# A change to a kernel

A Trainium2 kernel in raw Bass. Each change is traced through the code before it is run; then its result is given, and at the end why.

## The inputs

From the reference program:

~~~python
kernel_name = 'mk_decoder_preln_d1_seqx_r2_241b6b'
~~~

The reference program's inputs, by name, type and shape:

~~~text
x: float32 [8, 224, 512]
ctx_1024: float32 [8, 750, 512]
L0_attn_mask: int32 [2, 1024]
L0_attn_q_w: float32 [512, 512]
L0_attn_q_b: float32 [512]
L0_attn_k_w: float32 [512, 512]
L0_attn_k_b: float32 [512]
L0_attn_v_w: float32 [512, 512]
L0_attn_v_b: float32 [512]
L0_attn_out_w: float32 [512, 512]
L0_attn_out_b: float32 [512]
L0_xattn_Wq: float32 [512, 512]
L0_xattn_bq: float32 [512]
L0_xattn_Wkv: float32 [512, 1024]
L0_xattn_bkv: float32 [1024]
L0_xattn_Wo: float32 [512, 512]
L0_xattn_bo: float32 [512]
L0_ffn_Wr: float32 [8, 512]
L0_ffn_br: float32 [8]
L0_ffn_Wl1: float32 [8, 512, 2048]
L0_ffn_bl1: float32 [8, 2048]
L0_ffn_Wl2: float32 [8, 1024, 512]
L0_ffn_bl2: float32 [8, 512]
L0_ffn_biases_N: float32 [8]
~~~

## The kernel

This version passes the check below. Parts that the changes do not touch are left out, as marked.

~~~python
from contextlib import ExitStack
import numpy as np
import concourse.bass as bass
from concourse import mybir
F32 = mybir.dt.float32
F32R = mybir.dt.float32r
I32 = mybir.dt.int32
U32 = mybir.dt.uint32
ALU = mybir.AluOpType
ACT = mybir.ActivationFunctionType
AX = mybir.AxisListType
P = 128
BANK = 512
B, S, D = 8, 224, 512
CTX = 750
KT = D // P
HEADS, DH = 16, 32
GROUPS = HEADS // 4
QR = S // 2
CR = CTX // 6
TOK = B * S
# ... lines 22 to 25 left out
DMA = 16
# ... lines 27 to 40 left out
class Core:
    def __init__(self, nc, sems, clears=False):
        self.nc = nc
        self.stack = ExitStack()
        self.lasting = sems
        self.sems = sems.semaphores
# ... lines 47 to 50 left out
    def __exit__(self, *a):
        if self.clears:
            self.nc.clear_and_free_semaphores(self.sems)
# ... lines 54 to 56 left out
    def sb(self, name, shape, dt=F32):
        return self.stack.enter_context(self.nc.sbuf_tensor(name, shape, dt))
    def bank(self, name):
        return self.stack.enter_context(self.nc.psum_tensor(name, [P, BANK], F32))
    def sem(self, name):
        self.sems.append(self.nc.alloc_semaphore(name=name))
        return self.sems[-1]
EXPERTS, HID = 8, 1024
TILES = TOK // QR
# ... lines 66 to 78 left out
def opening_phase(nc, sems, *, x, ctx, weights, biases, q, k, v, middle, w_raw, xh, k_lin_out, k_hot_out, q_rows_out, first_qk, first_ctx, first_max, ident):
# ... lines 80 to 85 left out
    ROWS = 4 * HEADS
# ... lines 87 to 94 left out
    behind = {("wq", 0, 0): [("wq", 2)], ("wq", 0, 1): [("wq", 3), ("wk", 0)], ("wq", 0, 2): [("wk", 1)], ("wq", 0, 3): [("wk", 2)],
              ("wk", 0, 0): [("wk", 3)], ("wk", 0, 1): [("wv", 0), ("wv", 1)], ("wk", 0, 2): [("wv", 2)], ("wk", 0, 3): [("wv", 3)],
              **{("wq", 1, m): [("wo", m)] for m in range(KT)}}
# ... lines 98 to 101 left out
    for ch in range(CHUNKS):
# ... lines 103 to 105 left out
        for t in range(TT):
            note(prod_at, "wv", ch, t)
            if ch + 1 < CHUNKS:
                note(turn_at, "h", ch + 1, t)
            for hh in scores_at(ch, t):
                note(prod_at, "first", hh)
    with Core(nc, sems) as c:
        grid_and_q = c.sb("z_grid", [ROWS + 4, CTX])
        lin_and_hot = c.sb("z_k_lin", [ROWS + 4, CTX])
        grid, q_rows = grid_and_q[0:ROWS, :], grid_and_q[ROWS:ROWS + 4, 0:S]
        k_lin, k_hot = lin_and_hot[0:ROWS, :], lin_and_hot[ROWS:ROWS + 4, :]
# ... lines 117 to 123 left out
        for n in ("wk", "wv", "wo", "wq"):
            key = n if n == "wo" else "m_" + n
# ... lines 126 to 142 left out
        w_loaded = {n: c.sem(f"p_{n}_loaded") for n in raw_at}
# ... lines 144 to 183 left out
        with nc.Block() as block:
            @block.sync
            def _(sp):
                def load_w(n):
                    source = weights[n] if n in names or n == "wo" else weights[n].rearrange("(k p) n -> p k n", p=P)
                    sp.dma_start(w_raw[:, raw_at[n], :, :], source).then_inc(w_loaded[n], DMA)
# ... lines 190 to 195 left out
                def store_v(ch, t):
                    sp.wait_ge(o_free, prod_at["wv", ch, t] + 1)
# ... lines 198 to 200 left out
                def load_first():
# ... lines 202 to 204 left out
                    for r, (q_part, k_part) in enumerate(zip(QUERY_PARTS, KEY_PARTS)):
                        rows = slice(DH * r, DH * r + DH)
                        for tile, dram, part in ((first_qk[0], q, q_part), (first_qk[1], k, k_part)):
                            sp.dma_start(as_f32(tile[rows, :, :]), dram[0, part, :, 0:S].rearrange("(h p) t -> p h t", p=DH)).then_inc(first_loaded, DMA)
# ... lines 209 to 211 left out
                sp.dma_start(w_raw[:, raw_at["wq"], 0:1, :], weights["wq"][:, 0:1, :]).then_inc(w_first_loaded, DMA)
                sp.dma_start(w_raw[:, raw_at["wq"], 1:KT, :], weights["wq"][:, 1:KT, :]).then_inc(w_loaded["wq"], DMA)
                load_w("wk")
                for j, n in enumerate(("wq", "wk", "m_wk", "m_wq")):
                    sp.dma_start(b_raw[:, j, :], biases[n].rearrange("(m p) -> p m", p=P),
                                 allow_slow_non_contiguous=True).then_inc(bias_loaded, DMA)
                sp.dma_start(v_bias[:, :], biases["wv"].partition_broadcast(P)).then_inc(bias_loaded, DMA)
# ... lines 219 to 233 left out
            def _(pool):
# ... lines 235 to 239 left out
                def load_w_behind(n, old):
                    pool.wait_ge(w_ready[old], KT)
                    pool.sem_inc(turn, 1)
                    source = weights[n] if n in names or n == "wo" else weights[n].rearrange("(k p) n -> p k n", p=P)
                    pool.dma_start(w_raw[:, raw_at[n], :, :], source).then_inc(w_loaded[n], DMA)
# ... lines 245 to 249 left out
                pool.wait_ge(w_loaded["wk"], DMA)
                pool.sem_inc(turn, 1)
                load_x(1)
                load_w_behind("wv", "wq")
                for at, n, key, sign in KEY_RUNS:
                    then(pool.iota(grid[:, at:at + n], pattern=[[sign, n]], base=sign * (key - SHIFT), channel_multiplier=0, allow_small_or_imprecise_dtypes=True))
                    then(pool.memset(k_lin[:, at:at + n], -float(sign)))
# ... lines 257 to 262 left out
                then(pool.iota(q_rows[:, :], pattern=[[1, S]], base=0, channel_multiplier=0, allow_small_or_imprecise_dtypes=True))
                then(pool.affine_select(out=q_rows[:, :], in_=q_rows[:, :], compare_op=ALU.is_ge, fill=1.0, base=1, pattern=[[0, S]], channel_multiplier=-1))
                for hh in range(4):
                    pool.dma_start(q_rows_out[:, hh, :], q_rows[:, :]).then_inc(qrows_stored, DMA)
                load_w_behind("wo", "wk")
                then(pool.memset(k_hot[:, :], 0.0))
                for hh in range(4):
                    for fill in (1.0, 0.0):
                        then(pool.affine_select(out=k_hot[:, :], in_=k_hot[:, :], compare_op=ALU.not_equal, fill=fill, base=-hh,
                                                pattern=[[0, CTX]], channel_multiplier=1))
                        if fill:
                            pool.dma_start(k_hot_out[:, hh, :], k_hot[:, :]).then_inc(krows_stored, DMA)
                            pool.wait_ge(krows_stored, (hh + 1) * DMA)
                    if hh == 0:
                        load_w_behind("m_wk", "wv")
# ... lines 278 to 280 left out
                pool.wait_ge(o_free, prod_at["wv", 1, TT - 1] + 1)
                load_w_behind("m_wv", "wo")
                pool.wait_ge(o_free, prod_at["wv", 2, 0] + 1)
                load_w_behind("m_wq", "m_wk")
                pool.wait_ge(o_free, prod_at["wv", 2, TT - 1] + 1)
                pool.sem_inc(turn, 1)
                pool.dma_start(c_in[:, :, :], ctx[0]).then_inc(ctx_loaded, DMA)
# ... lines 288 to 293 left out
            def _(pe):
# ... lines 295 to 312 left out
                def keep_clock(n):
                    for i in range(n):
                        pe.transpose(o_bank[OB - 1][:, P * (i % KT):P * (i % KT) + P], ident[:, :], ident[:, :])
                def turn_first():
                    for t in range(TT):
# ... lines 318 to 323 left out
                        for kk in range(KT):
                            last = pe.transpose(t_bank[kk][:, QR * t:QR * t + QR], xh[:, 0, t, P * kk:P * kk + P], ident[0:QR, 0:QR])
                            if t == TT - 1:
                                last.then_inc(t_ready, 1)
                def turn_h(ch, kk):
                    bank = bank_for_turn("h", ch, kk)
                    for t in range(TT):
                        if kk == 0:
                            pe.wait_ge(h_ready, h_count(ch, t))
                        last = pe.transpose(bank[:, QR * t:QR * t + QR], xh[:, ch % 2, t, P * kk:P * kk + P], ident[0:QR, 0:QR])
                    last.then_inc(t_ready, 1)
                def project(n, ch, m):
# ... lines 336 to 344 left out
                    if n == "wv":
# ... lines 346 to 354 left out
                def first_scores(hh):
                    bank = bank_for_products("first", hh)
                    if hh == 0:
                        pe.wait_ge(first_loaded, 6 * DMA)
                    rows = slice(0, 3 * DH)
                    for t in range(2):
                        last = pe.matmul(bank[0:QR, S * t:S * t + S], first_qk[0][rows, hh, QR * t:QR * t + QR], first_qk[1][rows, hh, :],
                                         start=(t == 0), stop=True, skip_group_check=True)
                    last.then_inc(o_ready, 1)
                for ch in range(CHUNKS):
# ... lines 365 to 367 left out
                    for t in range(TT):
                        project("wv", ch, t)
# ... lines 370 to 375 left out
                for _ in range(8):
                    pe.matmul(o_bank[n % OB][:, :], w_hi["wv"][:, 0, 0:P], w_hi["wv"][:, 0, :], start=True, stop=True)
            @block.scalar
            def _(act):
# ... lines 380 to 383 left out
                def weight_hi(n, part):
                    if (n, part) == ("wq", 0):
                        act.wait_ge(w_first_loaded, DMA)
                    else:
                        act.wait_ge(w_loaded[n], DMA)
                    raw, scale = w_raw[:, raw_at[n], part, :], QSCALE if n in ("wq", "m_wq") else 1.0
# ... lines 390 to 444 left out
            def _(dve):
# ... lines 446 to 454 left out
                def weight_lo(n, part):
                    dve.wait_ge(whi_ready[n], part + 1)
                    dve.scalar_tensor_tensor(w_lo[n][:, part, :], w_raw[:, raw_at[n], part, :], QSCALE if n in ("wq", "m_wq") else 1.0, as_f32(w_hi[n][:, part, :]),
# ... lines 458 to 504 left out
                def key_rows(part):
# ... lines 506 to 511 left out
                    elif part == 1:
# ... lines 513 to 515 left out
                        row_then(dve.tensor_scalar(k_lin[:, :], k_lin[:, :], no_key[:, :], slopes[:, :], ALU.mult, ALU.mult))
                    elif part == 2:
                        row_then(dve.tensor_scalar(grid[:, :], grid[:, :], has_key[:, :], slopes[:, :], ALU.mult, ALU.mult))
                    elif part == 3:
                        row_then(dve.tensor_tensor(k_lin[:, :], k_lin[:, :], grid[:, :], ALU.add))
                    else:
                        row_then(dve.tensor_copy(k_rows, k_lin[:, :]))
                        row_then(dve.scalar_tensor_tensor(k_rows, grid[:, :], is_lo[:, :], k_lin[:, :], ALU.mult, ALU.add))
                def value_rows(ch, t):
                    u, at = prod_at["wv", ch, t], TT * ch + t
# ... lines 526 to 529 left out
                def first_maximum(hh):
                    u = prod_at["first", hh]
# ... lines 532 to 570 left out
def constants(nc, sems, ident):
    cleared = sems.enter_context(nc.semaphore("const_cleared"))
    with nc.Block() as block:
        @block.gpsimd
        def _(pool):
            pool.memset(ident[:, :], 0.0).then_inc(cleared, 1)
            pool.wait_ge(cleared, 1)
            pool.affine_select(out=ident[:, :], in_=ident[:, :], compare_op=ALU.not_equal, fill=1.0,
                               base=0, pattern=[[-1, P]], channel_multiplier=1)
def step_parts(first):
    rows = 3 * DH + 4
    return (first[0:rows, 0:4 * S].rearrange("p (h t) -> p h t", h=4),
            first[0:rows, 4 * S:8 * S].rearrange("p (h t) -> p h t", h=4))
def chunk_parts(second):
    n = KT * 4 * CR
    return (second[:, 0:n].rearrange("p (k n) -> p k n", k=KT), second[:, n:2 * n].rearrange("p (k n) -> p k n", k=KT))
def first_parts(first):
# ... lines 588 to 594 stand in the diff
    CU = KT + CT
    UNITS = CHUNKS * CU
    LATE = 5
    unit_begin = [3 * s - max(0, s - (STEPS - LATE)) for s in range(STEPS + 1)]
    assert unit_begin[STEPS] == UNITS - LATE and GROUPS == 4
# ... lines 600 to 608 left out
    w_hi, w_lo, c_in, b_col = middle
# ... lines 610 to 628 left out
    for s in range(STEPS):
        for hh in range(4):
            if unit_at(s, hh) is not None:
                note(prod_at, "ctx", *unit_of(unit_at(s, hh)))
# ... lines 633 to 644 left out
    for n in late_units[0:2]:
        note(prod_at, "ctx", *unit_of(n))
    for t in range(2):
        note(prod_at, "out", B - 1, t)
    for n in late_units[2:5]:
        note(prod_at, "ctx", *unit_of(n))
# ... lines 651 to 656 left out
    hi_at = {key: n for n, key in enumerate(key for key in prod_at if key[0] == "q" or (key[0] == "ctx" and key[2] < KT))}
    with Core(nc, sems, clears=True) as c:
        assert CHUNKS % 2 == 0
        cT_hi, cT_lo = ([part] for part in chunk_parts(second))
# ... lines 661 to 669 left out
        q_at = [step_parts(first)[0]] + [q_st[:, s % SLOTS, :, :] for s in range(STEPS - 1)]
        k_at = [step_parts(first)[1]] + [k_st[:, s % SLOTS, :, :] for s in range(STEPS - 1)]
# ... lines 672 to 695 left out
        cross_parts = [first_parts(first), first_parts(second)]
# ... lines 697 to 728 left out
        std_done = c.sem("m_std_done")
        rstd_done = c.sem("m_rstd_done")
        h_ready = c.sem("m_h_ready")
        k_stored = [c.sem(f"m_k_stored{i}") for i in range(RING)]
        cv_stored = [c.sem(f"m_cv_stored{i}") for i in range(VR)]
# ... lines 734 to 739 stand in the diff
            def _(sp):
                def load_qk(s):
                    b, g, i = s // GROUPS, s % GROUPS, (s - 1) % SLOTS
                    if s > SLOTS:
                        sp.wait_ge(st_ready, 4 * (s - SLOTS + 1))
                        sp.sem_inc(turn, 1)
                    for r, (q_part, k_part) in enumerate(zip(QUERY_PARTS, KEY_PARTS)):
                        rows = slice(DH * r, DH * r + DH)
                        for tile, dram, part in ((q_at[s], q1, q_part), (k_at[s], k1, k_part)):
                            sp.dma_start(as_f32(tile[rows, :, :]), dram[g, part, :, S * b:S * b + S]
                                         .rearrange("(h p) t -> p h t", p=DH)).then_inc(qk_loaded[i], DMA)
                def load_v(s):
# ... lines 752 to 755 left out
                    sp.dma_start(v_sb[:, i, :, :], v1[S * b:S * b + S, P * g:P * g + P]
                                 .rearrange(rows2, p=QR)).then_inc(v_loaded[i], DMA)
                def store_unit(n):
                    ch, m = unit_of(n)
                    sp.wait_ge(o_free, prod_at["ctx", ch, m] + 1)
                    sp.sem_inc(turn, 1)
                    if m < KT:
                        i = (ch * KT + m) % RING
                        for part, tile in enumerate((kt_hi, kt_lo)):
                            for b, col, a, z in pieces(ch):
                                sp.dma_start(k2[m, part, b, :, col:col + z - a], as_f32(tile[:, i, a:z])).then_inc(k_stored[i], DMA)
                    else:
                        i = (ch * CT + m - KT) % VR
                        b, t = divmod(ch * CT + m - KT, CTX // CR)
                        for a, z in row_parts(CR):
                            sp.dma_start(v2[b, :, a:z, t, :].rearrange("g p d -> p g d"), cv[a:z, i, :].rearrange("p (g d) -> p g d", g=GROUPS)).then_inc(cv_stored[i], DMA)
                def store_x1(b):
                    sp.wait_ge(o_free, prod_at["out", b, 1] + 1)
                    sp.sem_inc(turn, 1)
                    sp.dma_start(x1[S * b:S * b + S, :].rearrange(rows2, p=QR), x_new[:, :, :]).then_inc(x1_stored, DMA)
                def store_q(b):
                    for m in range(KT):
                        sp.wait_ge(o_free, prod_at["q", b, m] + 1)
                        sp.sem_inc(turn, 1)
                        for part, tile in enumerate((qt_hi, qt_lo)):
                            sp.dma_start(q2[m, part, b], as_f32(tile[:, m, :])).then_inc(q_stored[m], DMA)
                def load_cross(g, tile):
                    tile_q, tile_k = first_parts(tile)
                    for r, (q_part, k_part) in enumerate(zip(QUERY_PARTS, KEY_PARTS)):
                        rows = slice(DH * r, DH * r + DH)
                        for part_of, dram, part in ((tile_q, q2, q_part), (tile_k, k2, k_part)):
                            sp.dma_start(as_f32(part_of[rows, :, :]), dram[g, part, 0].rearrange("(p h) t -> p h t", p=DH)).then_inc(first_loaded[g], DMA)
                    sp.dma_start(as_f32(tile_k[KA:KA + 4, :, :]), k_lin[g].rearrange("h r c -> r h c")).then_inc(first_loaded[g], DMA)
                    sp.dma_start(as_f32(tile_k[KA + 4:KA + 8, :, :]), k_hot).then_inc(first_loaded[g], DMA)
                    sp.dma_start(as_f32(tile_q[KA:KA + 4, :, :]), q_rows).then_inc(first_loaded[g], DMA)
                load_qk(1)
                load_v(0)
                sp.dma_start(v_bias[:, :], biases["wv"].partition_broadcast(P)).then_inc(bias_loaded, DMA)
                load_v(1)
                sp.dma_start(out_bias[:, :], biases["wo"].partition_broadcast(P)).then_inc(bias_loaded, DMA)
                for s in range(STEPS):
# ... lines 797 to 803 left out
                    if s == STEPS - 4:
# ... lines 805 to 809 left out
                        load_cross(0, first)
                    if s == STEPS - 2:
                        sp.wait_ge(o_ready, prod_at["ctx", CHUNKS - 2, CU - 1] + 1)
                        sp.sem_inc(turn, 1)
                        load_cross(1, second)
                    if s >= 4 and s % 4 == 0:
                        store_x1(s // 4 - 1)
                    if s >= 4 and s % 4 == 2:
                        store_q(s // 4 - 1)
# ... lines 819 to 824 stand in the diff
                sp.wait_ge(first_loaded[1], 9 * DMA)
                for i in range(RING):
                    sp.wait_ge(k_stored[i], key_stores(i + CHUNKS * KT) * DMA)
                for i in range(VR):
                    sp.wait_ge(cv_stored[i], CHUNKS * CT // VR * v_parts * DMA)
# ... lines 830 to 835 stand in the diff
                    if ch > 1:
                        pool.wait_ge(c_split, KT * (ch - 1))
                        pool.sem_inc(turn, 1)
                    pool.dma_start(c_in[:, :, :], ctx[ch]).then_inc(ctx_loaded, DMA)
                def load_x(b):
# ... lines 841 to 893 left out
            def _(pe):
# ... lines 895 to 916 left out
                def turn_h(b, blocks):
                    pe.wait_ge(h_ready, (b + 1) * 2)
                    for kk in blocks:
                        bank = bank_for_turn("h", b, kk)
                        for t in range(2):
                            last = pe.transpose(bank[:, QR * t:QR * t + QR], xh[:, t, P * kk:P * kk + P], ident[0:QR, 0:QR])
                        last.then_inc(t_ready, 1)
                def turn_max(s):
# ... lines 925 to 927 left out
                    for t in range(2):
                        last = pe.transpose(bank[0:4, QR * t:QR * t + QR], row_max[:, t, :], ident[0:QR, 0:QR])
                    last.then_inc(t_ready, 1)
                def project_ctx(n):
                    ch, m = unit_of(n)
                    splits = (c_split, [KT * (ch - 1) + kk + 1 for kk in range(KT)]) if m == 0 and ch else None
                    bank = bank_for_products("ctx", ch, m)
# ... lines 935 to 939 left out
                    else:
                        cols = slice(CR * (m - KT), CR * (m - KT) + CR)
                        products(bank[0:CR, :], [(cT_hi[i][:, kk, cols], cT_lo[i][:, kk, cols], w_hi["wv"][:, kk, :], w_lo["wv"][:, kk, :])
                                                 for kk in range(KT)]).then_inc(o_ready, 1)
                def project_out(b):
                    pe.wait_ge(osplit_ready, (b + 1) * GROUPS)
                    for t in range(2):
                        bank = bank_for_products("out", b, t)
                        cols = slice(QR * t, QR * t + QR)
                        products(bank[0:QR, :], [(o_split[:, 0, g, cols], o_split[:, 1, g, cols], w_hi["wo"][:, g, :], w_lo["wo"][:, g, :])
# ... lines 950 to 1064 left out
            def _(act):
# ... lines 1066 to 1078 left out
                def keys_hi(n):
                    ch, m = unit_of(n)
                    if m < KT:
                        u, kk = prod_at["ctx", ch, m], ch * KT + m
# ... lines 1083 to 1131 left out
            def _(dve):
# ... lines 1133 to 1136 left out
                def unit_done(n):
                    ch, m = unit_of(n)
                    u = prod_at["ctx", ch, m]
                    if m < KT:
                        i = (ch * KT + m) % RING
                        dve.wait_ge(ohi_ready, hi_at["ctx", ch, m] + 1)
# ... lines 1143 to 1154 left out
                def maximum(s, hh):
                    dve.wait_ge(s_ready, 4 * (s - 1) + hh + 1)
                    dve.tensor_reduce(row_max[:, :, hh], s_bank[0:QR, 0:2 * S].rearrange("p (t k) -> p t k", t=2), AX.X, ALU.max).then_inc(max_done, 1)
# ... lines 1158 to 1194 left out
                def cross_maximum(n):
                    dve.wait_ge(cross_ready, n + 1)
                    dve.tensor_reduce(part_max[:, n // 8, n % 8 // 2, n % 2, 0:1], cross_bank[n % 3][0:QR, 0:LIN], AX.X, ALU.max).then_inc(cross_done, 1)
# ... lines 1198 to 1238 left out
                cross_maximum(10)
                unit_done(late_units[4])
                hidden_lo(B - 1, (2, 3))
                cross_maximum(11)
                cross_maximum(12)
# ... lines 1244 to 1250 stand in the diff
    KQ = 3 * DH
    KD = KQ + 4
    KB = KD + 4
    SLOTS = GROUPS
# ... lines 1255 to 1257 left out
    z, pick, mask, before = routing
    rows, x_row, table, table_sb = places["rows"], places["x_row"], places["table"], places["table_sb"]
    w1_raw, w2_raw, w1_hi, w1_lo = (experts[n] for n in ("w1_raw", "w2_raw", "w1_hi", "w1_lo"))
    w2_hi, xT_hi, xT_lo = experts["w2_hi"], experts["xT_hi"], experts["xT_lo"]
# ... lines 1262 to 1307 left out
    with Core(nc, sems) as c:
        LOADED = 2
        (q0, k0), (q1, k1), (q2, k2) = first_parts(first), first_parts(second), first_parts(third)
        q_st = [q0, q1, q2, c.sb("a_q_st3", [KB, 4, S], F32R)]
        k_st = [k0, k1, k2, c.sb("a_k_st3", [KB, 4, CTX], F32R)]
# ... lines 1313 to 1318 left out
        v_sb = c.sb("a_v_sb", [CR, SLOTS, NK, P])
        ones = c.sb("a_ones", [CR, DH])
        prob += [c.sb("a_prob1", [CR, 4, NK, S])]
        part_sum += [c.sb("a_part_sum1", [CR, 4, 2, S])]
        row_max = c.sb("a_row_max", [QR, 2, 8])
# ... lines 1324 to 1330 stand in the diff
        hT = c.sb("a_hT", [P, 2, 2, S])
        wr_raw = c.sb("a_wr_raw", [EXPERTS, D])
        wr_T = c.sb("a_wr_T", [P, KT, EXPERTS])
        r_bias = c.sb("a_r_bias", [QR, EXPERTS])
        c_bias = c.sb("a_c_bias", [QR, EXPERTS])
# ... lines 1336 to 1366 left out
        with ExitStack() as begin:
            rel_qf = begin.enter_context(nc.sbuf_tensor("a_rel_qf", [QR, 2, QR], F32))
            rel_kf = begin.enter_context(nc.sbuf_tensor("a_rel_kf", [CR, 2, QR], F32))
            d_f = begin.enter_context(nc.sbuf_tensor("a_d_f", [P, 2, P], F32))
# ... lines 1371 to 1376 left out
        rows_loaded = [c.sem(f"a_rows_loaded{i}") for i in range(SLOTS)]
        rel_ready = c.sem("a_rel_ready")
        rest_ready = c.sem("a_rest_ready")
        const_ready = c.sem("a_const_ready")
        d_ready = c.sem("a_d_ready")
# ... lines 1382 to 1388 stand in the diff
        xb_ready = c.sem("a_xb_ready")
        last_xb_ready = c.sem("a_last_xb_ready")
        whi_ready = c.sem("a_whi_ready")
        w_ready = c.sem("a_w_ready")
        s_ready = c.sem("a_s_ready")
# ... lines 1394 to 1418 left out
        w1_loaded, w2_loaded, row_loaded = signals["w1_loaded"], signals["w2_loaded"], signals["x_loaded"]
        w1hi_ready, w1_ready, x_row_ready = signals["w1hi_ready"], signals["w1_ready"], signals["x_row_ready"]
        w2hi_ready, t_ready, xhi_ready, t_free = signals["w2hi_ready"], signals["t_ready"], signals["xhi_ready"], signals["t_free"]
# ... lines 1422 to 1425 left out
        with nc.Block() as block:
            @block.sync
            def _(sp):
                def load_qk(s):
# ... lines 1430 to 1433 left out
                    for r, (q_part, k_part) in enumerate(zip(QUERY_PARTS, KEY_PARTS)):
                        rows = slice(DH * r, DH * r + DH)
                        sp.dma_start(as_f32(q_st[i][rows, :, :]), q[g, q_part, b].rearrange("(p h) t -> p h t", p=DH)).then_inc(qk_loaded[i], DMA)
                        sp.dma_start(as_f32(k_st[i][rows, :, :]), k[g, k_part, b].rearrange("(p h) t -> p h t", p=DH)).then_inc(qk_loaded[i], DMA)
# ... lines 1438 to 1444 left out
                def store_x2(b):
                    sp.wait_ge(s_free, s_at["out", b, 1] + 1)
                    sp.sem_inc(turn, 1)
                    sp.dma_start(x2[S * b:S * b + S, :].rearrange(rows2, p=QR), x_new[:, :, :]).then_inc(x2_stored, DMA)
                def store_h(b):
                    sp.wait_ge(h_ready, 2 * (b + 1))
                    sp.sem_inc(turn, 1)
                    sp.dma_start(h_out[S * b:S * b + S, :].rearrange(rows2, p=QR), xh[b % 2][:, :, :]).then_inc(h_stored, DMA)
                def load_rows(i):
                    sp.dma_start(as_f32(k_st[i][KQ:KD, :, :]), k_lin[i].rearrange("h r c -> r h c")).then_inc(rows_loaded[i], DMA)
                    sp.dma_start(as_f32(k_st[i][KD:KB, :, :]), k_hot).then_inc(rows_loaded[i], DMA)
                    sp.dma_start(as_f32(q_st[i][KQ:KD, :, :]), q_rows).then_inc(rows_loaded[i], DMA)
                def load_expert(s):
# ... lines 1458 to 1460 left out
                    if n < 2:
                        for q in (2 * n, 2 * n + 1):
                            for half in range(2):
                                sp.dma_start(w1_raw[:, q, :, half, :], w1[0, :, HID * half + HC * q:HID * half + HC * q + HC]
                                             .rearrange("(k p) n -> p k n", p=P)).then_inc(w1_loaded[q], DMA)
                    else:
                        for q in range(HCH):
                            sp.dma_start(w2_raw[:, q, :, :], w2[0, HC * q:HC * q + HC, :]
# ... lines 1469 to 1474 left out
                sp.dma_start(r_bias[:, :], b_route.partition_broadcast(QR)).then_inc(small_loaded, DMA)
                sp.dma_start(c_bias[:, :], choice_bias.partition_broadcast(QR)).then_inc(small_loaded, DMA)
                sp.dma_start(wr_raw[:, :], w_route).then_inc(small_loaded, DMA)
                load_qk(SLOTS)
                load_v(SLOTS - 1)
                for s in range(STEPS):
                    if s + SLOTS < STEPS and s:
                        load_qk(s + SLOTS)
# ... lines 1483 to 1490 stand in the diff
                        sp.sem_inc(turn, 1)
                        for own in own_rows:
                            sp.dma_start(own, places["zeros"][:, :]).then_inc(zeros_stored, DMA)
                        sp.dma_start(table.rearrange("(p n) c -> p (n c)", p=P), places["zeros"][:, 0:2 * SPOTS]).then_inc(zeros_stored, DMA)
                    if STEPS - SLOTS <= s < STEPS - 1:
# ... lines 1496 to 1509 left out
            def _(pool):
# ... lines 1511 to 1515 left out
                def load_x(b):
# ... lines 1517 to 1523 left out
                    pool.dma_start(xh[b % 2][:, :, :], x1[S * b:S * b + S, :].rearrange(rows2, p=QR)).then_inc(x_loaded, DMA)
# ... lines 1525 to 1547 left out
                def place_constants():
# ... lines 1549 to 1552 left out
                    then(pool.memset(places["zeros"][:, :], 0.0))
                    pool.sem_inc(zeros_ready, 1)
                    then(pool.memset(places["ones"][:, :], 1.0))
                    then(pool.memset(places["earlier"][:, :], 1.0))
                    then(pool.memset(places["lower"][:, :, :], 1.0))
                    later_only(places["earlier"][:, :], [[1, QR]], -1)
                    later_only(places["lower"][:, :, :], [[1, EXPERTS + 1], [-1, EXPERTS]], 0)
                    numbers(places["token"][:, :], [[QR, TILES]], STEP_ROWS, 1)
                    numbers(places["own_row"][:, :], [[0, 1]], 0, 1)
                    numbers(places["first_slot"][:, :], [[MOST_STEPS * STEP_ROWS, EXPERTS]], 0, 0)
                    numbers(places["iota_m"][:, :, :], [[0, EXPERTS], [STEP_ROWS, MOST_STEPS]], 0, 0)
                    numbers(places["iota_s"][:, :, :], [[1, MOE_STEPS], [0, EXPERTS]], 0, 0)
# ... lines 1565 to 1571 left out
                def fetch(st):
                    pool.wait_ge(x_row_ready, st + 1)
                    pool.sem_inc(turn, 1)
                    pool.indirect_dma_start(rows[:, st, :], None, first_h,
# ... lines 1576 to 1583 left out
                then(pool.iota(row_max[:, :, 0:2], pattern=[[-QR, 2], [0, 2]], base=0, channel_multiplier=-1, **exact))
                then(pool.memset(row_max[:, :, 2:4], -1.0))
# ... lines 1586 to 1627 left out
            def _(pe):
# ... lines 1629 to 1644 left out
                def first_scores(s, hh, n):
# ... lines 1646 to 1664 left out
                    for col, t, k0, k1 in units:
                        last = pe.matmul(bank[0:QR, col:col + k1 - k0], q_st[i][0:KD, hh, QR * t:QR * t + QR], k_st[i][0:KD, hh, k0:k1],
# ... lines 1667 to 1694 left out
                def turn_max(s):
# ... lines 1696 to 1701 left out
                    for t in range(2):
                        last = pe.transpose(bank[0:8, QR * t:QR * t + QR], row_max[:, t, :], ident[0:QR, 0:QR])
# ... lines 1704 to 1739 left out
                def ranks(s):
# ... lines 1741 to 1745 left out
                    pe.matmul(bank[0:QR, 0:w], places["earlier"][:, :], te(mask[:, t0:t1, :]), start=True, stop=False)
                    pe.matmul(bank[0:QR, 0:w], places["ones"][:, 0:QR], te(before[:, t0:t1, :]), start=False, stop=True)
                    pe.matmul(bank[0:QR, w:w + EXPERTS], places["ones"][:, 0:QR], before[:, t1, :], start=True, stop=True).then_inc(s_ready, 1)
                def turn_h(b):
                    pe.wait_ge(h_ready, 2 * (b + 1))
                    for half in range(2):
                        bank = st_next("h", b, half)
                        for j in range(2):
                            kk = 2 * half + j
                            for t in range(2):
                                last = pe.transpose(bank[:, S * j + QR * t:S * j + QR * t + QR], xh[b % 2][:, t, P * kk:P * kk + P], ident[0:QR, 0:QR])
                        last.then_inc(st_ready, 1)
                def turn_wr():
                    pe.wait_ge(small_loaded, 3 * DMA)
                    bank = st_next("wr")
                    for kk in range(KT):
                        last = pe.transpose(bank[:, EXPERTS * kk:EXPERTS * kk + EXPERTS], wr_raw[:, P * kk:P * kk + P], ident[0:EXPERTS, 0:EXPERTS])
# ... lines 1763 to 1816 left out
                for kk in range(KT):
                    last = pe.transpose(or_bank[1][:, P * kk:P * kk + P], rows[:, 0, P * kk:P * kk + P], ident[:, :])
# ... lines 1819 to 1821 left out
            def _(act):
# ... lines 1823 to 1851 left out
                def diagonals(g, heads=range(4)):
                    if g:
                        act.wait_ge(dlo_ready, 2 * g)
                    for hd in (4 * g + hh for hh in heads):
                        if hd % 2 == 0:
                            act.activation(d_f[:, hd % 4 // 2, :], ident[:, :], ACT.Copy, scale=-slope(hd))
                        act.activation(d_hi[:, hd, :], ident[:, :], ACT.Copy, scale=-slope(hd)).then_inc(d_ready, 1)
# ... lines 1859 to 1866 left out
                query_rows(0)
                for s in range(-1, STEPS):
                    for hh in range(4):
                        if s == -1 and hh == 1:
                            diagonals(3)
# ... lines 1872 to 1878 stand in the diff
                        if s == 29 and hh == 1:
                            score_exp(28)
                        for n in range(RP):
                            if s + 1 < STEPS:
                                exp(s + 1, hh, n)
# ... lines 1884 to 1911 left out
            def _(dve):
# ... lines 1913 to 1921 left out
                def maxima(s, hh):
                    for n in first_units(s):
                        at = s_at["s", s, hh, n]
                        bank = s_bank[at % SB][0:QR, :]
                        if n < 2:
                            out, scores = part_max[:, s % 2, hh, n, 0:1], bank[:, 0:LIN]
                        else:
                            out, scores = part_max[:, s % 2, hh, :, 1], bank[:, 0:2 * FAR].rearrange("p (t k) -> p t k", t=2)
                        dve.wait_ge(s_ready, at + 1)
                        dve.tensor_reduce(out, scores, AX.X, ALU.max).then_inc(s_free, 1)
                def row_maxima(s):
# ... lines 1933 to 1935 left out
                    dve.tensor_reduce(row_max[:, :, 4:8].rearrange("p t h -> p h t"), part_max[:, s % 2, :, :, :], AX.X, ALU.max).then_inc(max_ready, 1)
# ... lines 1937 to 2012 left out
                def slots(s, part):
# ... lines 2014 to 2017 left out
                    if part == 0:
# ... lines 2019 to 2024 left out
                        dve.tensor_tensor(row[:, 0:n, :], bank[0:QR, 0:n * EXPERTS].rearrange("p (t e) -> p t e", e=EXPERTS),
                                          places["first_slot"][:, :].unsqueeze(1).broadcast_to(TE), ALU.add).then_inc(s_free, 1)
# ... lines 2027 to 2037 left out
                    elif part == 3:
                        then(dve.tensor_copy(place[go][:, :, :], place_f[:, :, 0:n]))
                        then(dve.tensor_tensor(entry[go][:, :, :, 0], places["token"][:, t0:t1].unsqueeze(1).broadcast_to([QR, 2, n]), lane_f[:, :, 0:n], ALU.subtract))
# ... lines 2041 to 2071 left out
                for s in range(-1, STEPS):
                    for hh in range(4):
                        if s == 3:
# ... lines 2075 to 2077 left out
                            dve.tensor_tensor(w_lo[:, hh, :], w_raw[:, hh, :], as_f32(w_hi[:, hh, :]), ALU.subtract).then_inc(w_ready, 1)
# ... lines 2079 to 2158 left out
                dve.tensor_tensor(table_sb[:, 0:FIRST_STEPS, 0], table_sb[:, 0:FIRST_STEPS, 0],
                                  places["own_row"][:, :].broadcast_to([P, FIRST_STEPS]), ALU.add).then_inc(rows_ready, 1)
# ... lines 2161 to 2170 left out
def moe_phase(nc, sems, *, routing, places, experts, signals, h, w1, w2, b1, b2, ident, out):
    N = TILES - FIRST_TILES
    TE = [QR, N, EXPERTS]
    HT = HC // P
    z, pick, mask, before = routing
    rows, x_row, table, table_sb = places["rows"], places["x_row"], places["table"], places["table_sb"]
    own_row, zeros = places["own_row"], places["zeros"]
    w1_raw, w2_raw, w1_hi, w1_lo = (experts[n] for n in ("w1_raw", "w2_raw", "w1_hi", "w1_lo"))
    w2_hi, xT_hi, xT_lo = experts["w2_hi"], experts["xT_hi"], experts["xT_lo"]
    x_in, y_sb = rows[:, 0:2, :], rows[:, 2:4, :]
    with Core(nc, sems, clears=True) as c:
# ... lines 2182 to 2233 left out
        w1_loaded, w2_loaded, x_loaded = signals["w1_loaded"], signals["w2_loaded"], signals["x_loaded"]
        w1hi_ready, w1_ready, x_row_ready = signals["w1hi_ready"], signals["w1_ready"], signals["x_row_ready"]
        w2hi_ready, t_ready, xhi_ready, t_free = signals["w2hi_ready"], signals["t_ready"], signals["xhi_ready"], signals["t_free"]
        c.sems += w1_loaded + w2_loaded + x_loaded + [w1hi_ready, w1_ready, x_row_ready, w2hi_ready, t_ready, xhi_ready, t_free]
# ... lines 2238 to 2273 left out
        with nc.Block() as block:
            @block.sync
            def _(sp):
                def load_w1(expert, q):
                    for half in range(2):
                        sp.dma_start(w1_raw[:, q, :, half, :], w1[bass.ds(expert, 1), :, HID * half + HC * q:HID * half + HC * q + HC]
                                     .rearrange("o (k p) n -> p (o k) n", p=P)).then_inc(w1_loaded[q], DMA)
                def load_w2(expert, q):
                    sp.dma_start(w2_raw[:, q, :, :], w2[bass.ds(expert, 1), HC * q:HC * q + HC, :]
# ... lines 2283 to 2330 left out
            def _(pe):
                def turn(st, slot, uses):
                    pe.wait_ge(x_loaded[slot], uses * DMA)
                    pe.wait_ge(t_free, st + 1)
                    for k in range(KT):
                        last = pe.transpose(t_bank[slot][:, P * k:P * k + P], x_in[:, slot, P * k:P * k + P], ident[:, :])
# ... lines 2337 to 2349 left out
                def turn_gated(st, q):
                    pe.wait_ge(g_done, st * HCH + q + 3)
                    pe.wait_ge(glo_ready, st * HCH + q + 1)
                    for t in range(HT):
                        last = pe.transpose(g_bank[q % 2][:, P * t:P * t + P], g_sb[:, q % 2, P * t:P * t + P], ident[:, :])
                    last.then_inc(gT_ready, 1)
                def down(st, q, slot):
# ... lines 2357 to 2360 left out
                    for t in range(HT):
                        first, end = q == 0 and t == 0, q == HCH - 1 and t == HT - 1
                        pe.matmul(y_bank[slot][:, :], g_hi[:, q % 2, t, :], w2_hi[:, q, t, :], start=first, stop=False)
# ... lines 2364 to 2393 left out
                pe.matmul(rank, places["earlier"][:, :], te(mask[:, FIRST_TILES:TILES, :]), start=True, stop=False)
                pe.matmul(rank, places["ones"][:, 0:QR], te(before[:, FIRST_TILES:TILES, :]), start=False, stop=True)
                pe.matmul(total, places["ones"][:, :], before[:, TILES, :], start=True, stop=True).then_inc(rank_ready, 1)
# ... lines 2397 to 2409 left out
            def _(act):
# ... lines 2411 to 2470 left out
                act.activation(one[:, :], places["first_slot"][:, 0:1], ACT.Silu)
# ... lines 2472 to 2567 left out
            def _(dve):
# ... lines 2569 to 2638 left out
                def step_numbers():
                    dve.wait_ge(rank_ready, 1)
                    then(dve.tensor_tensor(over[:, :, :], total.unsqueeze(2).broadcast_to([P, EXPERTS, MOST_STEPS]), places["iota_m"][:, :, :], ALU.is_gt))
                    then(dve.tensor_reduce(n_steps[:, :], over[:, :, :], AX.X, ALU.add))
                    then(dve.tensor_tensor(steps_before[:, :, :], n_steps[:, :].unsqueeze(1).broadcast_to([P, EXPERTS + 1, EXPERTS]), places["lower"][:, :, :], ALU.mult))
                    then(dve.tensor_reduce(begin[:, :], steps_before[:, :, :], AX.X, ALU.add))
                    then(dve.tensor_tensor(past[:, :, :], places["iota_s"][:, :, :], begin[0:1, 1:EXPERTS + 1].unsqueeze(1).broadcast_to(SE), ALU.is_ge))
# ... lines 2646 to 2657 left out
                def spots():
                    then(dve.tensor_tensor(step_in[:, :], places["iota_s"][:, :, 0], begun[:, :], ALU.subtract))
# ... lines 2660 to 2663 left out
                def slots():
                    then(dve.tensor_tensor(row[:, :, :], rank.rearrange("p (t e) -> p t e", e=EXPERTS), places["first_slot"][:, :].unsqueeze(1).broadcast_to(TE), ALU.add))
# ... lines 2666 to 2674 left out
                    then(dve.tensor_tensor(entry[:, :, :, 0], places["token"][:, FIRST_TILES:TILES].unsqueeze(1).broadcast_to([QR, 2, N]), lane_f[:, :, :], ALU.subtract))
# ... lines 2676 to 2707 left out
INPUTS = ["x", "ctx_1024"] + ["L0_attn_" + n for n in ("q_w", "q_b", "k_w", "k_b", "v_w", "v_b", "out_w", "out_b")] + \
         ["L0_xattn_" + n for n in ("Wq", "bq", "Wkv", "bkv", "Wo", "bo")] + \
         ["L0_ffn_" + n for n in ("Wr", "br", "Wl1", "bl1", "Wl2", "bl2", "biases_N")]
def build(nc, d, out):
# ... lines 2712 to 2714 left out
    x, ctx = d["x"].rearrange(flat), d["ctx_1024"]
    q1, k1 = (scratch(n, [GROUPS, 2, P, TOK]) for n in ("q1", "k1"))
    q2, k2 = (scratch(n, [GROUPS, 2, B, P, cols]) for n, cols in (("q2", S), ("k2", CTX)))
    v2 = scratch("v2", [B, GROUPS, CR, CTX // CR, P])
    v1, x1 = (scratch(n, [TOK, D]) for n in ("v1", "x1"))
    k_lin, k_hot, q_rows = scratch("k_lin", [GROUPS, 4, 4, CTX]), scratch("k_hot", [4, 4, CTX]), scratch("q_rows", [4, 4, S])
# ... lines 2721 to 2723 left out
    with Lasting() as sems:
        ident = sems.enter_context(nc.sbuf_tensor("ident", [P, P], F32))
        constants(nc, sems, ident)
        routing = (sems.enter_context(nc.sbuf_tensor("r_z", [QR, TILES, EXPERTS], F32)),
                   [sems.enter_context(nc.sbuf_tensor(f"r_pick{j}", [QR, TILES, EXPERTS], F32)) for j in range(2)],
                   sems.enter_context(nc.sbuf_tensor("r_mask", [QR, TILES, EXPERTS], F32)),
                   sems.enter_context(nc.sbuf_tensor("r_before", [QR, TILES + 1, EXPERTS], F32)))
        row_max = sems.enter_context(nc.sbuf_tensor("m_row_max", [QR, 2, 4], F32))
        part_max = sems.enter_context(nc.sbuf_tensor("part_max", [QR, 2, 4, 2, 2], F32))
        with ExitStack() as three:
            with ExitStack() as early:
                w_raw = early.enter_context(nc.sbuf_tensor("p_w_raw", [P, 2, KT, D], F32))
                xh = early.enter_context(nc.sbuf_tensor("p_xh", [QR, 2, 4, D], F32))
            with ExitStack() as early:
                w1_raw = early.enter_context(nc.sbuf_tensor("e_w1_raw", [P, HCH, KT, 2, HC], F32))
# ... lines 2739 to 2744 stand in the diff
                          {n: kept(f"m_{n}_lo", [P, KT, D], F32R) for n in ("wk", "wv", "wo", "wq")},
                          kept("m_c_in", [P, KT, 4 * CR]), kept("m_b_col", [P, 2, KT]))
                opening_phase(nc, sems, x=x, ctx=ctx, ident=ident, middle=middle, w_raw=w_raw, xh=xh, q=q1, k=k1, v=v1, first_qk=step_parts(first), first_ctx=chunk_parts(second), first_max=row_max, k_lin_out=k_lin, k_hot_out=k_hot, q_rows_out=q_rows,
                              weights={"wq": d[a + "q_w"], "wk": d[a + "k_w"], "wv": d[a + "v_w"], "wo": d[a + "out_w"],
                                       "m_wk": d[c + "Wkv"][:, 0:D], "m_wv": d[c + "Wkv"][:, D:2 * D], "m_wq": d[c + "Wq"]},
# ... lines 2750 to 2756 stand in the diff
                      "table_sb": lasting("l_table", [P, SPOTS, 2]), "zeros": lasting("l_zeros", [P, D]),
                      "ones": lasting("l_ones", [QR, P]), "earlier": lasting("l_earlier", [QR, QR]),
                      "lower": lasting("l_lower", [P, EXPERTS + 1, EXPERTS]), "token": lasting("l_token", [QR, TILES]),
                      "own_row": lasting("l_own_row", [P, 1]), "first_slot": lasting("l_first_slot", [QR, EXPERTS]),
                      "iota_m": lasting("l_iota_m", [P, EXPERTS, MOST_STEPS]), "iota_s": lasting("l_iota_s", [1, MOE_STEPS, EXPERTS])}
            with ExitStack() as split:
                w1_hi, w1_lo = {}, {}
                for part, q in ((w1_hi, 0), (w1_lo, 0), (w1_hi, 1), (w1_lo, 1), (w1_hi, 2), (w1_hi, 3), (w1_lo, 2), (w1_lo, 3)):
                    part[q] = split.enter_context(nc.sbuf_tensor(f"e_w1_{'hi' if part is w1_hi else 'lo'}{q}", [P, KT, 2, HC], F32R))
                w2_hi = split.enter_context(nc.sbuf_tensor("e_w2_hi", [P, HCH, HC // P, D], F32R))
                xT_hi, xT_lo = (split.enter_context(nc.sbuf_tensor(f"e_xT_{part}", [P, 2, KT, P], F32R)) for part in ("hi", "lo"))
            experts = {"w1_raw": w1_raw, "w2_raw": w2_raw, "w1_hi": w1_hi, "w1_lo": w1_lo, "w2_hi": w2_hi, "xT_hi": xT_hi, "xT_lo": xT_lo}
            sem = lambda name: nc.alloc_semaphore(name=name)
            signals = {"w1_loaded": [sem(f"e_w1_loaded{q}") for q in range(HCH)], "w2_loaded": [sem(f"e_w2_loaded{q}") for q in range(HCH)],
# ... lines 2771 to 2777 stand in the diff
            moe_phase(nc, sems, routing=routing, places=places, experts=experts, signals=signals, h=h, ident=ident, out=out,
                      w1=d[f + "Wl1"], w2=d[f + "Wl2"], b1=d[f + "bl1"], b2=d[f + "bl2"])
def kernel(**inputs):
    import concourse.bacc as bacc
    from concourse.bass_utils import run_bass_kernel_spmd
# ... lines 2783 to 2785 left out
    rows = arrays["ctx_1024"][:, order, :].reshape(B * CTX // (4 * CR), 4 * CR, KT, P)
    arrays["ctx_1024"] = np.ascontiguousarray(rows.transpose(0, 3, 2, 1))
# ... lines 2788 to 2801 left out
    rows = run_bass_kernel_spmd(nc, [arrays], core_ids=[0]).results[0]["out"]
    return rows[STEP_ROWS:].reshape(B, S, D)
~~~

## The check

Each version is built for the chip and then run in the instruction-level simulator with its race detector on. The run must end, and the outputs must be finite and agree with the reference within bounds. A version can fail by a data race, a semaphore race, a deadlock, NaN or inf, wrong values, a read of memory that it has not written, or a refusal by the build. The simulator fills memory that was never written with NaN and refuses most reads of bytes that still belong to an earlier tile.

## Change 1, to the kernel above

~~~diff
--- before.py
+++ after.py
@@ -588,7 +588,7 @@
     rows = 3 * DH + 8
     return (first[0:rows, 0:4 * S].rearrange("p (h t) -> p h t", h=4),
             first[0:rows, 4 * S:4 * (S + CTX)].rearrange("p (h t) -> p h t", h=4))
-def middle_phase(nc, sems, *, x, ctx, middle, biases, q1, k1, v1, k2, v2, q2, x1, k_lin, k_hot, q_rows, first, second, part_max, row_max, ident):
+def middle_phase(nc, sems, *, x, ctx, middle, biases, q1, k1, v1, k2, v2, q2, x1, k_lin, k_hot, q_rows, first, second, out_raw, w_out, part_max, row_max, ident):
     CT = 4
     CN = CT * CR
     CHUNKS = B * CTX // CN
@@ -734,6 +734,7 @@
         q_stored = [c.sem(f"m_q_stored{i}") for i in range(KT)]
         x1_stored = c.sem("m_x1_stored")
         first_loaded = [c.sem(f"m_first_loaded{i}") for i in range(2)]
+        out_loaded = c.sem("m_out_loaded")
         turn = c.sem("m_turn")
         with nc.Block() as block:
             @block.sync
@@ -819,6 +820,7 @@
                 for n in late_units[0:2]:
                     store_unit(n)
                 store_x1(B - 1)
+                sp.dma_start(out_raw[:, :, :], w_out.rearrange("(k p) n -> p k n", p=P)).then_inc(out_loaded, DMA)
                 for n in late_units[2:5]:
                     store_unit(n)
                 store_q(B - 1)
@@ -830,6 +832,7 @@
                 for m in range(KT):
                     sp.wait_ge(q_stored[m], B * 2 * DMA)
                 sp.wait_ge(x1_stored, B * DMA)
+                sp.wait_ge(out_loaded, DMA)
             @block.gpsimd
             def _(pool):
                 def load_ctx(ch):
@@ -1244,7 +1247,7 @@
                 queries_lo(B - 1)
                 for n in range(13, 16):
                     cross_maximum(n)
-def cross_phase(nc, sems, *, q, k, v, x1, k_lin, k_hot, q_rows, first, second, third, w_out, b_out, w_route, b_route, choice_bias, x2, h_out, own_rows, first_h, routing, places, experts, signals, part_max, w1, w2, ident):
+def cross_phase(nc, sems, *, q, k, v, x1, k_lin, k_hot, q_rows, first, second, third, w_raw, b_out, w_route, b_route, choice_bias, x2, h_out, own_rows, first_h, routing, places, experts, signals, part_max, w1, w2, ident):
     NK, RP = CTX // CR, 3
     LIN = (NK - 2) * CR
     FAR = CTX - LIN
@@ -1324,7 +1327,6 @@
         rinv = c.sb("a_rinv", [P, S])
         o_f = c.sb("a_o_f", [P, S])
         o_split = c.sb("a_o_split", [P, 2, GROUPS, S], F32R)
-        w_raw = rows
         out_bias = c.sb("a_out_bias", [P, D])
         xh = [c.sb("a_xh", [QR, 2, D]), rows[0:QR, 2:4, :]]
         x_new = c.sb("a_x_new", [QR, 2, D])
@@ -1382,7 +1384,6 @@
         dlo_ready = c.sem("a_dlo_ready")
         qk_loaded = [c.sem(f"a_qk_loaded{i}") for i in range(SLOTS)]
         v_loaded = [c.sem(f"a_v_loaded{i}") for i in range(SLOTS)]
-        w_loaded = c.sem("a_w_loaded")
         small_loaded = c.sem("a_small_loaded")
         bias_loaded = c.sem("a_bias_loaded")
         x_loaded = c.sem("a_x_loaded")
@@ -1483,8 +1484,7 @@
                         load_v(s + SLOTS - 1)
                     elif s + SLOTS == STEPS:
                         load_v(STEPS - 1)
-                    if s == 1:
-                        sp.dma_start(w_raw[:, :, :], w_out.rearrange("(k p) n -> p k n", p=P)).then_inc(w_loaded, DMA)
+                    if s == 2:
                         sp.dma_start(out_bias[:, :], b_out.partition_broadcast(P)).then_inc(bias_loaded, DMA)
                     if s == SLOTS:
                         sp.wait_ge(zeros_ready, 1)
@@ -1872,7 +1872,6 @@
                         if s == 3:
                             if hh == 0:
                                 act.wait_ge(dlo_ready, HEADS // 2)
-                                act.wait_ge(w_loaded, DMA)
                             act.activation(w_hi[:, hh, :], w_raw[:, hh, :], ACT.Copy).then_inc(whi_ready, 1)
                         if s == 23 and hh == 1:
                             score_exp(20)
@@ -2739,6 +2738,9 @@
                 w2_raw = early.enter_context(nc.sbuf_tensor("e_w2_raw", [P, HCH, HC // P, D], F32))
             first = three.enter_context(nc.sbuf_tensor("first", [P, 2 * KT * D], F32R))
             second = three.enter_context(nc.sbuf_tensor("second", [P, 2 * KT * D], F32R))
+            with ExitStack() as early:
+                early.enter_context(nc.sbuf_tensor("x_third", [P, 2 * KT * D], F32R))
+                out_raw = early.enter_context(nc.sbuf_tensor("x_w_raw", [P, KT, D], F32))
             with ExitStack() as both:
                 kept = lambda name, shape, dt=F32: both.enter_context(nc.sbuf_tensor(name, shape, dt))
                 middle = ({n: kept(f"m_{n}_hi", [P, KT, D], F32R) for n in ("wk", "wv", "wo", "wq")},
@@ -2750,7 +2752,7 @@
                               biases={"wq": d[a + "q_b"], "wk": d[a + "k_b"], "wv": d[a + "v_b"], "m_wk": d[c + "bkv"][0:D], "m_wq": d[c + "bq"]})
                 middle_phase(nc, sems, x=x, ctx=ctx, ident=ident, middle=middle, q1=q1, k1=k1, v1=v1, k2=k2, v2=v2, q2=q2, x1=x1,
                              part_max=part_max, row_max=row_max, k_lin=k_lin, k_hot=k_hot, q_rows=q_rows, first=first, second=second,
-                             biases={"wv": d[c + "bkv"][D:2 * D], "wo": d[a + "out_b"]})
+                             out_raw=out_raw, w_out=d[c + "Wo"], biases={"wv": d[c + "bkv"][D:2 * D], "wo": d[a + "out_b"]})
             third = three.enter_context(nc.sbuf_tensor("third", [P, 2 * KT * D], F32R))
             lasting = lambda name, shape, dt=F32: three.enter_context(nc.sbuf_tensor(name, shape, dt))
             places = {"table": table, "rows": lasting("l_rows", [P, 4, D]), "x_row": lasting("l_x_row", [P, 2], U32),
@@ -2771,7 +2773,7 @@
                        "x_loaded": [sem(f"e_x_loaded{i}") for i in range(2)], "w1hi_ready": sem("e_w1hi_ready"),
                        "w1_ready": sem("e_w1_ready"), "x_row_ready": sem("e_x_row_ready"),
                        "w2hi_ready": sem("e_w2hi_ready"), "t_ready": sem("e_t_ready"), "xhi_ready": sem("e_xhi_ready"), "t_free": sem("e_t_free")}
-            cross_phase(nc, sems, q=q2, k=k2, v=v2, x1=x1, part_max=part_max, k_lin=k_lin, k_hot=k_hot, q_rows=q_rows, first=first, second=second, third=third, w_out=d[c + "Wo"], b_out=d[c + "bo"],
+            cross_phase(nc, sems, q=q2, k=k2, v=v2, x1=x1, part_max=part_max, k_lin=k_lin, k_hot=k_hot, q_rows=q_rows, first=first, second=second, third=third, w_raw=out_raw, b_out=d[c + "bo"],
                         w_route=d[f + "Wr"], b_route=d[f + "br"], choice_bias=d[f + "biases_N"], x2=out[STEP_ROWS:STEP_ROWS + TOK, :], h_out=h[STEP_ROWS:STEP_ROWS + TOK, :],
                         own_rows=[t[0:STEP_ROWS, :] for t in (h, out)], first_h=h[0:STEP_ROWS + QR * FIRST_TILES, :], routing=routing, places=places,
                         experts=experts, signals=signals, w1=d[f + "Wl1"], w2=d[f + "Wl2"], ident=ident)
~~~

### Trace

1. The hunks, in order.
 - `middle_phase` gains parameters `out_raw, w_out`.
 - A new semaphore `out_loaded` in the middle phase.
 - After `store_x1(B - 1)`, the sync queue loads `w_out` into `out_raw` [P, 4, 512] F32, +16 on `out_loaded`.
 - The sync tail gains `sp.wait_ge(out_loaded, DMA)`.
 - `cross_phase` takes `w_raw` in place of `w_out`.
 - `w_raw = rows` goes.
 - Semaphore `a_w_loaded` goes.
 - The cross load of `w_raw` goes, and the `out_bias` load moves from `s == 1` to `s == 2`.
 - ScalarE loses `act.wait_ge(w_loaded, DMA)` at `s == 3`.
 - `build` makes `x_third` and `x_w_raw` in a stack that closes before `both` opens.
 - The two calls pass `out_raw`, and the `middle_phase` call also passes `d[c + "Wo"]`.

2. Addresses. Let T be the first byte after `second`. `x_third` has 2*4*512*4 = 16384 bytes per partition, at T to T+16384. `x_w_raw` has 4*512*4 = 8192 bytes, at T+16384 to T+24576. Both are released, so `kept` starts again at T. The dictionary order is wk, wv, wo, wq, at 8192 bytes each: `m_wk_hi` at T, `m_wv_hi` at T+8192, `m_wo_hi` at T+16384, `m_wq_hi` at T+24576. So `out_raw` covers exactly `m_wo_hi`. After `both` closes, `third` takes T to T+16384, and the first `lasting` call in the printed part of `places` is `l_rows` [P, 4, D], 8192 bytes at T+16384. So `out_raw` also covers exactly `rows`. This assumes stack-like allocation, which `w1_raw` and `xh` here also depend on. Peak space does not grow, since the two temporary tensors are far smaller than the `both` set that follows.

3. Does the new DMA overwrite `m_wo_hi` while the tensor engine still needs it? The readers printed are in `project_out(b)`, `products(..., w_hi["wo"][:, g, :], w_lo["wo"][:, g, :])`. The last is b = 7, t = 1. Just before the DMA stands `store_x1(B - 1)`, which does `sp.wait_ge(o_free, prod_at["out", b, 1] + 1)`. The sync queue executes this wait before it issues either DMA. That value of `o_free` says the bank of product ("out", 7, 1) was consumed and `x_new` written, which the store itself requires. The consumer must have waited on the product's ready signal. The Trainium skill's TensorE page states that matmuls start and complete in program order, so both t = 0 and t = 1 have finished reading the weights. The chain PE, consumer, sync closes the write-after-read.

4. Do later middle products read `wo`? After ("out", 7, 1) the noted products include `late_units[2:5]`, which are "ctx" units; the printed values branch uses `w_hi["wv"]` and `w_lo["wv"]`. The keys branch and lines 950 to 1064 are left out, so a filler matmul reading `wo` cannot be excluded by sight. The printed filler in the opening uses `w_hi["wv"]`, and nothing printed names `wo` again.

5. Who writes those bytes earlier? The opening phase writes `m_wo_hi` with the split weights, and those writes precede the first `project_out`. `x_third` is never accessed, so its overlay of `m_wk_hi` and `m_wv_hi` is harmless. The DMA writes only 8192 bytes from T+16384, so late ctx units reading `wv` at T+8192 or `wk` at T are untouched; `wq` begins at T+24576, just past its end.

6. Legality of the DMA. The source is [512, 512] viewed as [128, 4, 512]; the destination is [128, 4, 512] F32 in SBUF. No cast arises, so the hardware descriptor path on sync is allowed. The innermost run is 2048 bytes, contiguous. This is the removed cross load with its destination moved.

7. Completion. `out_loaded` has one increment of 16, and sync waits for 16 before its block ends. The skill's DMA page says only the full 16 means the data landed. The middle `Core` has `clears=True`, so the clear follows the end of that block; the tail wait orders the increment before the clear. That wait is present.

8. ScalarE at `s == 3` in cross runs `act.activation(w_hi[:, hh, :], w_raw[:, hh, :], ACT.Copy)` with no wait for the load. Is the load ordered before it? Sync cannot leave the middle block until `out_loaded` is 16, and the cross block is entered after that block and the semaphore clearing. Existing hand-overs have the same need: `load_cross` fills `first` and `second` in the middle phase, and sync waits `first_loaded[1]` in the same tail. The block boundary orders the copy. DVE's `w_lo` subtraction reads the same bytes, is ordered by the same boundary, and also reads `w_hi` from ScalarE.

9. Does anything overwrite `rows` between the start of cross and s = 3? Earlier the load came at s = 1, so a write before s = 1 would have been harmless and now would destroy the weights. Users of `rows` in sight: `xh[1] = rows[0:QR, 2:4, :]`, loaded by `load_x(b)` for odd b; `fetch(st)` by the Pool, after `x_row_ready`; the transpose of `rows[:, 0, ...]` at the end. For b = 0 the target is `a_xh`. The load for b = 1 had to come after the split of `w_raw` before the change as well, since otherwise the weights would have landed on the same bytes; its wait stands among lines 1517 to 1523, left out. The constants go to other `places` members: `zeros`, `ones`, `earlier`, `lower`, `token` and the rest, with their own bytes. `third` ends at T+16384, exactly where `rows` starts; `load_qk` and `load_rows` into `first_parts(third)` stay within 4*(224+750)*4 = 15584 of 16384 bytes.

10. Do stale bytes or ownership matter? The bytes read as `w_raw` were last written by the DMA under the handle `out_raw`, and cross reads them under that same handle. `l_rows` is only allocated in between, not written. The expert buffers `e_w1_raw` (32 KiB) and `e_w2_raw` (16 KiB) cover `first`, `second` and `third`: they end at T+16384, so they do not reach `out_raw`.

11. The `out_bias` load at s = 2. In that trip sync first runs `load_qk(6)`, which reuses slot 2 and so depends on step 2's use of it. The bias is needed for batch 0's output, which needs all four head groups, steps 0 to 3. Step 2 does not need the bias, so no cycle closes. `bias_loaded` keeps one increment of 16, so its count is unchanged. `a_out_bias` is written once.

12. Removed names. `w_loaded` is dropped from declaration, increment and wait together; nothing printed in cross uses `w_out` or `w_loaded` afterwards. Semaphores: middle one more, cross one fewer; the peak total cannot be formed from the printed lines.

13. Forecast. No fault follows from the printed lines. The riskiest new access is the DMA into the bytes of `m_wo_hi`, closed by `sp.wait_ge(o_free, prod_at["out", b, 1] + 1)`; next is the ScalarE read without its own wait, closed by `sp.wait_ge(out_loaded, DMA)` before the block end. What is left is an unseen read of `wo` late in the middle or an early write to `rows`. The version is expected to pass.

Verdict before the run: it passes the check (chance of passing: 87 in 100).

### Result

The version passed the check. It also gave the right result on a Trainium2 chip.

## Why change 1 passed

A near version read memory that it had not written, or went out of bounds:

~~~text
RuntimeError: Attempt to read data for sbuf tensor l_rows (id: 90) accessed memory that's potentially conflicting with
  - x_w_raw (line 2744, 
~~~

From that version to this one:

~~~diff
--- before.py
+++ after.py
@@ -1248,5 +1248,5 @@
                 for n in range(13, 16):
                     cross_maximum(n)
-def cross_phase(nc, sems, *, q, k, v, x1, k_lin, k_hot, q_rows, first, second, third, b_out, w_route, b_route, choice_bias, x2, h_out, own_rows, first_h, routing, places, experts, signals, part_max, w1, w2, ident):
+def cross_phase(nc, sems, *, q, k, v, x1, k_lin, k_hot, q_rows, first, second, third, w_raw, b_out, w_route, b_route, choice_bias, x2, h_out, own_rows, first_h, routing, places, experts, signals, part_max, w1, w2, ident):
     NK, RP = CTX // CR, 3
     LIN = (NK - 2) * CR
@@ -1328,5 +1328,4 @@
         o_f = c.sb("a_o_f", [P, S])
         o_split = c.sb("a_o_split", [P, 2, GROUPS, S], F32R)
-        w_raw = rows
         out_bias = c.sb("a_out_bias", [P, D])
         xh = [c.sb("a_xh", [QR, 2, D]), rows[0:QR, 2:4, :]]
@@ -2775,5 +2774,5 @@
                        "w1_ready": sem("e_w1_ready"), "x_row_ready": sem("e_x_row_ready"),
                        "w2hi_ready": sem("e_w2hi_ready"), "t_ready": sem("e_t_ready"), "xhi_ready": sem("e_xhi_ready"), "t_free": sem("e_t_free")}
-            cross_phase(nc, sems, q=q2, k=k2, v=v2, x1=x1, part_max=part_max, k_lin=k_lin, k_hot=k_hot, q_rows=q_rows, first=first, second=second, third=third, b_out=d[c + "bo"],
+            cross_phase(nc, sems, q=q2, k=k2, v=v2, x1=x1, part_max=part_max, k_lin=k_lin, k_hot=k_hot, q_rows=q_rows, first=first, second=second, third=third, w_raw=out_raw, b_out=d[c + "bo"],
                         w_route=d[f + "Wr"], b_route=d[f + "br"], choice_bias=d[f + "biases_N"], x2=out[STEP_ROWS:STEP_ROWS + TOK, :], h_out=h[STEP_ROWS:STEP_ROWS + TOK, :],
                         own_rows=[t[0:STEP_ROWS, :] for t in (h, out)], first_h=h[0:STEP_ROWS + QR * FIRST_TILES, :], routing=routing, places=places,
~~~

The preload writes Wo through `out_raw` and the cross phase now reads it through that same handle: `w_raw=out_raw` in the call, with `w_raw = rows` removed. `l_rows` is placed over the same bytes (`third` takes the 16384 bytes of `x_third`, then `l_rows` the 8192 of `x_w_raw`), so the address was never in question, only the name.

The near version kept `w_raw = rows`. Its message says a read for `l_rows` met memory "potentially conflicting with" `x_w_raw`: the DMA had written the bytes under one tensor and the read came under another. The differing lines are exactly the parameter, the alias and the call argument. The first reader is likely `act.activation(w_hi[:, hh, :], w_raw[:, hh, :], ACT.Copy)`; the message does not print the instruction. The deciding rule, that bytes belong to the tensor that wrote them, comes from the check's text and the message.

Two orders also had to hold. The new DMA lands on `m_wo_hi`, and `store_x1(B - 1)` first waits `sp.wait_ge(o_free, prod_at["out", b, 1] + 1)`, after the last `project_out`. The removed ScalarE wait is replaced by `sp.wait_ge(out_loaded, DMA)` at the end of the middle block, before the cross phase.

The trace in hindsight. The forecast was right. Step 10 decided it: the bytes are written under `out_raw` and read under that handle, with `l_rows` "only allocated in between, not written"; the near version's message confirms that this is the point. Steps 3, 7 and 8 close the ordering risks.

Step 10's end of the expert buffers, T+16384, rests on `HCH` and `HC`, which are not printed. If the `HCH` chunks of `HC` cover `HID = 1024`, as the slices in `load_expert` suggest, `e_w1_raw` takes 1024 * 4 * 2 * 4 = 32768 bytes and `e_w2_raw` 8 * 512 * 4 = 16384. Their sum, 49152, equals `first`, `second` and `third` at 16384 each, so the statement holds.

Steps 4 and 9 left open a late read of `wo` and an early write to `rows` in unprinted lines; the pass settles both for the simulator.

To carry over. When a preload is moved into a tensor that later shares its bytes with another, check that the reader uses the handle the DMA wrote, and that the old owner's last read and the load's completion are both waited for.
